# A change to a kernel

A Trainium2 kernel in Tile for eight cores. Each change is traced through the code before it is run; then its result is given, and at the end why.

## The kernel

This version passes the check below. Parts that the changes do not touch are left out, as marked.

~~~python
from concourse import mybir
import concourse.bass as bass
from concourse.masks import make_identity
from concourse.kernels.custom_comms.mesh import (
    tile_mesh_allgather_device,
    tile_mesh_einops_device,
)
G8 = [list(range(8))]
BF = mybir.dt.bfloat16
F32 = mybir.dt.float32
F16 = mybir.dt.float16
I32 = mybir.dt.int32
U32 = mybir.dt.uint32
AF = mybir.ActivationFunctionType
OP = mybir.AluOpType
AX = mybir.AxisListType
CORES = ("core_a", "core_b", "hbm")
RND = 1536.0
EPS = 1e-5
CAP = 321
ISQ = 1.0 / (32.0 ** 0.5)
SLOTS = [(0, 128), (128, 128), (256, 65)]
def input_shard_spec():
    return {
        "x": (CORES, None, None),
        "ctx_1024": (CORES, None, None),
        "L0_ffn_w1": (CORES, None, None),
        "L0_ffn_w2": (CORES, None, None),
    }
PIECES = [(0, 256), (256, 256)]
def layer_norm(nc, sb, x, out, cst, tag, parts=1):
    w = 512 // parts
    st = sb.tile([128, parts, 6], F32, name="ln_st_" + tag)
    mv = sb.tile([128, 2], F32, name="ln_mv_" + tag)
    lv = sb.tile([128, 1], F32, name="ln_lv_" + tag)
    rs = sb.tile([128, 1], F32, name="ln_rs_" + tag)
    for i in range(parts):
        nc.vector.bn_stats(st[:, i, :], x[:, i * w : (i + 1) * w])
    nc.vector.bn_aggr(mv[:], st[:])
    nc.scalar.activation(lv[:], mv[:, 1:2], AF.Ln, bias=cst["eps"][:])
    nc.scalar.activation(rs[:], lv[:], AF.Exp, scale=-0.5)
    nc.vector.tensor_scalar(out=out, in0=x, scalar1=mv[:, 0:1], scalar2=rs[:], op0=OP.subtract, op1=OP.mult)
def all_max(tc, sb, ps, m, cols, cst, tag, warm=None):
    nc = tc.nc
    n, k = m.shape[1], len(cols)
    ag = sb.tile([128, 8, n], F32, name="gm_ag_" + tag)
    tile_mesh_allgather_device(tc, ag[:], m[:], "R p f -> S p R f", replica_groups=G8)
    mr = sb.tile([128, k], F32, name="gm_mr_" + tag)
    dg = sb.tile([128, k, 128], F32, name="gm_dg_" + tag)
    pb = ps.tile([128, k, 128], F32, name="gm_pb_" + tag, tag="tiny", bufs=1)
    for i, (a, b) in enumerate(cols):
        nc.vector.tensor_reduce(out=mr[:, i : i + 1], in_=ag[:, :, a:b], op=OP.max, axis=AX.XY)
    for i in range(k):
        nc.vector.tensor_scalar(out=dg[:, i, :], in0=cst["identf"][:], scalar1=mr[:, i : i + 1], scalar2=None, op0=OP.mult)
        nc.tensor.matmul(pb[:, i, :], lhsT=cst["ones128"][:], rhs=dg[:, i, :], start=True, stop=True)
    return pb
def keep_warm(nc, ps_tile, cst, n):
    for _ in range(n):
        nc.tensor.matmul(ps_tile, lhsT=cst["warm"][:, 0:128], rhs=cst["warm"][:, 0:128], start=True, stop=True, skip_group_check=True)
def constants(nc, cp):
    c = {}
    nc.scalar.preload_act_table_set("natural_log_exp_and_others")
    c["warm"] = cp.tile([128, 512], BF, name="warm")
    nc.vector.memset(c["warm"][:], 0.0)
    c["identf"] = cp.tile([128, 128], F32, name="identf")
    make_identity(nc, c["identf"][:])
    c["eps"] = cp.tile([128, 1], F32, name="eps")
    nc.vector.memset(c["eps"][:], EPS)
    c["rnd"] = cp.tile([128, 1], F32, name="rnd")
    nc.vector.memset(c["rnd"][:], RND)
    c["ones32"] = cp.tile([128, 32], BF, name="ones32")
    nc.vector.memset(c["ones32"][:], 1.0)
    c["ones1"] = cp.tile([1, 128], BF, name="ones1")
    nc.vector.memset(c["ones1"][:], 1.0)
    c["one8"] = cp.tile([128, 8], F32, name="one8")
    nc.vector.memset(c["one8"][:], 1.0)
    c["ident"] = cp.tile([128, 128], BF, name="ident")
    nc.vector.tensor_copy(c["ident"][:], c["identf"][:])
    c["ones128"] = cp.tile([128, 128], F32, name="ones128")
    nc.gpsimd.memset(c["ones128"][:], 1.0)
    c["mask_i"] = cp.tile([128, 128], I32, name="mask_i")
    nc.gpsimd.iota(c["mask_i"][:], pattern=[[-1, 128]], base=128, channel_multiplier=1)
    c["keyrow"] = cp.tile([128, 128], F32, name="keyrow")
    nc.gpsimd.iota(c["keyrow"][:], pattern=[[4, 4], [16, 8], [1, 4]], base=0, channel_multiplier=0, allow_small_or_imprecise_dtypes=True)
    c["slot"] = cp.tile([128, CAP], BF, name="slotiota")
    nc.gpsimd.iota(c["slot"][:], pattern=[[1, CAP]], base=-160, channel_multiplier=0, allow_small_or_imprecise_dtypes=True)
    c["iota8"] = cp.tile([128, 8], F32, name="iota8")
    nc.gpsimd.iota(c["iota8"][:], pattern=[[1, 8]], base=0, channel_multiplier=0, allow_small_or_imprecise_dtypes=True)
    return c
def late_constants(nc, cp, c):
    mi = c["mask_i"]
    nc.vector.tensor_single_scalar(out=mi[:], in_=mi[:], scalar=3, op=OP.bitwise_and)
    mf = cp.tile([128, 128], F32, name="mask_f")
    nc.vector.tensor_copy(mf[:], mi[:])
    c["mk"] = cp.tile([128, 128], BF, name="mk")
    c["mq"] = cp.tile([128, 128], BF, name="mq")
    nc.vector.memset(c["mk"][:], 0.0)
    nc.vector.memset(c["mq"][:], 0.0)
    nc.vector.tensor_scalar(out=c["mk"][0:4, :], in0=mf[0:4, :], scalar1=0.0, scalar2=None, op0=OP.is_equal)
    nc.vector.tensor_scalar(out=c["mq"][0:4, :], in0=mf[0:4, :], scalar1=0.0, scalar2=1e30, op0=OP.is_equal, op1=OP.mult)
    nc.vector.memset(c["mk"][32:33, :], 1.0)
    nc.vector.memset(c["mq"][32:33, :], -1e30)
    kr = c["keyrow"]
    kd = cp.tile([128, 128], F32, name="keydiag")
    nc.vector.tensor_mul(kd[:], kr[:], c["identf"][:])
    kc = cp.tile([128, 1], F32, name="keycol")
    nc.vector.reduce_sum(kc[:], kd[:], axis=AX.X)
    c["before"] = cp.tile([128, 128], BF, name="before")
    nc.vector.tensor_scalar(out=c["before"][:], in0=kr[:], scalar1=kc[:], scalar2=None, op0=OP.is_gt)
def load_my_weights(nc, ins, t, sb, pid):
    t["wn"] = sb.tile([128, 2, 512], BF, name="wn")
    in_w, out_w = ins["L0_attn_in_w"], ins["L0_attn_out_w"]
    nc.sync.dma_start(out=t["wn"][:, 0, :], in_=in_w[bass.ds(pid * 128, 128), :])
    nc.sync.dma_start(out=t["wn"][0:64, 1, :], in_=in_w[bass.ds(pid * 64 + 1024, 64), :])
    nc.sync.dma_start(out=t["wn"][64:128, 1, :], in_=out_w[bass.ds(pid * 64, 64), :])
def load_inputs(tc, ins, kp, sb, pid):
    nc = tc.nc
    t = {}
    def plain(name, shape, src, pool, eng=nc.sync):
        t[name] = pool.tile(shape, BF, name=name)
        eng.dma_start(out=t[name][:], in_=src)
    def trans(name, src, rows, parts, pool):
        t[name] = pool.tile([128, 4, rows], BF, name=name)
        n = rows // parts
        for i in range(parts):
            nc.sync.dma_start_transpose(out=t[name][:, :, i * n : (i + 1) * n], in_=src[i * n : (i + 1) * n, :])
    ctx = ins["ctx_1024"][0]
    plain("x", [128, 512], ins["x"][0], kp, nc.scalar)
    trans("WkT0", ins["L0_xattn_Wk"][0:256, :], 256, 1, sb)
    trans("ctxT0", ctx[0:256, :], 256, 1, sb)
    trans("WkT1", ins["L0_xattn_Wk"][256:512, :], 256, 1, sb)
    trans("ctxT1", ctx[256:512, :], 256, 1, sb)
    trans("WvT", ins["L0_xattn_Wv"][:, :], 512, 1, sb)
    trans("WqT", ins["L0_xattn_Wq"][:, :], 512, 1, sb)
    for c in range(2, 8):
        trans("ctxT%d" % c, ctx[256 * c : 256 * c + 256, :], 256, 1, sb)
        if c == 3:
            load_my_weights(nc, ins, t, sb, pid)
    trans("WoT", ins["L0_xattn_Wo"][:, :], 512, 1, sb)
    plain("rw", [8, 512], ins["L0_ffn_router_w"][:, :], kp)
    plain("ib", [1, 1536], ins["L0_attn_in_b"][:].unsqueeze(0), kp)
    plain("ob", [1, 512], ins["L0_attn_out_b"][:].unsqueeze(0), kp)
    t["w1"] = kp.tile([128, 4, 2048], BF, name="w1")
    t["w2"] = kp.tile([128, 16, 512], BF, name="w2")
    t["w1_src"] = ins["L0_ffn_w1"][0].rearrange("(k p) f -> p k f", p=128)
    t["w2_src"] = ins["L0_ffn_w2"][0].rearrange("(k p) f -> p k f", p=128)
    return t
def cross_attention(tc, t, kp, cp, sb, ps, cst, x1):
    nc = tc.nc
    W = Weights(tc, t, kp, sb, ps, cst)
    KT = [sb.tile([128, 4, 256], BF, name="KT%d" % c) for c in range(8)]
    V = [sb.tile([128, 512], BF, name="V%d" % i) for i in range(16)]
    QT = sb.tile([128, 4, 128], BF, name="QT")
    O = ps.tile([128, 4, 128], F32, name="O")
    den = ps.tile([128, 512], F32, name="den")
    PT, A = {}, {}
    rwT = kp.tile([128, 4, 8], BF, name="rwT")
    xn = sb.tile([128, 512], BF, name="xn")
    layer_norm(nc, sb, t["x"][:], xn[:], cst, "a")
    def k_group(c, gs):
        p = ps.tile([128, 512], F32, name="pk", tag="pj", bufs=2)
        for i, g in enumerate(gs):
            for e in range(4):
                nc.tensor.matmul(p[:, i * 256 : (i + 1) * 256], lhsT=t["WkT%d" % (g // 2)][:, e, g % 2 * 128 : g % 2 * 128 + 128], rhs=t["ctxT%d" % c][:, e, :], start=(e == 0), stop=(e == 3))
        nc.vector.tensor_copy(KT[c][:, gs[0] : gs[-1] + 1, :], p[:, 0 : 256 * len(gs)].rearrange("p (g k) -> p g k", g=len(gs)))
    def v_group(i):
        p = ps.tile([128, 512], F32, name="pv", tag="pj", bufs=2)
        o = (i % 2) * 128
        for e in range(4):
            nc.tensor.matmul(p[:], lhsT=t["ctxT%d" % (i // 2)][:, e, o : o + 128], rhs=t["WvT"][:, e, :], start=(e == 0), stop=(e == 3))
        nc.vector.tensor_copy(V[i][:], p[:])
    def scores(i):
        S = ps.tile([128, 4, 512], F32, name="S")
        o = (i % 2) * 128
        for g in range(4):
            for j in range(4):
                r = slice(32 * j, 32 * j + 32)
                nc.tensor.matmul(S[:, j, g * 128 : (g + 1) * 128], lhsT=KT[i // 2][r, g, o : o + 128], rhs=QT[r, g, :], start=True, stop=True)
        P = sb.tile([128, 4, 512], BF, name="P", bufs=6)
        nc.scalar.activation(P[:], S[:], AF.Exp, scale=ISQ)
        PT[i] = P
        if i % 2 and i < 12:
            A[i // 2] = sb.tile([128, 4, 512], BF, name="A", bufs=3)
            nc.gpsimd.tensor_tensor(out=A[i // 2][:], in0=PT[i - 1][:], in1=P[:], op=OP.add)
    def row_sum(src, first, last):
        for j in range(4):
            nc.tensor.matmul(den[32 * j : 32 * j + 32, :], lhsT=cst["ones32"][:], rhs=src[:, j, :], start=first, stop=last, skip_group_check=True)
    def av(i):
        P = PT[i]
        for g in range(4):
            for j in range(4):
                h = g * 4 + j
                nc.tensor.matmul(O[32 * j : 32 * j + 32, g, :], lhsT=V[i][:, 32 * h : 32 * h + 32], rhs=P[:, j, g * 128 : (g + 1) * 128],
                                 start=(i == 0 and g == 0), stop=(i == 15), skip_group_check=True)
        if i >= 12:
            row_sum(P, False, i == 15)
        if i % 2 and 5 <= i:
            p = (i - 5) // 2
            row_sum(A[p], p == 0, False)
    if True:
        wp = ps.tile([128, 512], F32, name="wp", tag="pj", bufs=2)
        for i in range(10):
            nc.tensor.matmul(wp[:], lhsT=cst["warm"][:, 0:128], rhs=cst["warm"][:], start=True, stop=True)
        k_group(0, (0, 1))
        k_group(0, (2, 3))
        pt = ps.tile([128, 4, 128], BF, name="pt_a", tag="pj", bufs=2)
        for e in range(4):
            nc.tensor.transpose(pt[:, e, :], xn[:, e * 128 : (e + 1) * 128], cst["ident"][:])
        xnT = sb.tile([128, 4, 128], BF, name="xnT")
        nc.vector.tensor_copy(xnT[:], pt[:])
        k_group(1, (0, 1))
        k_group(1, (2, 3))
        v_group(0)
        pq = ps.tile([128, 4, 128], F32, name="pq", tag="pj", bufs=2)
        for g in range(4):
            for e in range(4):
                nc.tensor.matmul(pq[:, g, :], lhsT=t["WqT"][:, e, g * 128 : (g + 1) * 128], rhs=xnT[:, e, :], start=(e == 0), stop=(e == 3))
        nc.vector.tensor_copy(QT[:], pq[:])
        v_group(1)
        work = [("k", c, (g,)) for c in range(2, 8) for g in range(4)]
        order = work[:2]
        for n in range(14):
            order += [("v", n + 2, None)] + work[2 * n + 2 : 2 * n + 4]
        cost = {"k": 1, "v": 2}
        total = sum(cost[k[0]] for k in order[:-1])
        done, adone, vdone, spent = 0, 0, 2, 0
        for i in range(16):
            if i == 3:
                W.max_send()
            scores(i)
            while i < 15 and adone < min(i, vdone - (1 if i < 14 else 0)):
                av(adone)
                adone += 1
            while done < len(order) and (i == 15 or (done < len(order) - 1 and spent < (i + 1) * total / 15)):
                kind, n, gs = order[done]
                if kind == "k":
                    k_group(n, gs)
                else:
                    v_group(n)
                    vdone += 1
                spent += cost[kind]
                done += 1
            if i == 1:
                late_constants(nc, cp, cst)
            if i == 7:
                W.max_spread()
            if i == 8:
                W.max_receive()
            if i == 8:
                prw = ps.tile([128, 4, 8], BF, name="prw", tag="pj", bufs=2)
                for e in range(4):
                    nc.tensor.transpose(prw[:, e, :], t["rw"][:, e * 128 : (e + 1) * 128], cst["ident"][0:8, 0:8])
                nc.vector.tensor_copy(rwT[:], prw[:])
            if i == 10:
                W.quantise()
                W.finish()
        while adone < 16:
            av(adone)
            adone += 1
        wp = ps.tile([128, 512], F32, name="wp", tag="pj", bufs=2)
        keep_warm(nc, wp[:, 0:128], cst, 30)
    lden = sb.tile([128, 512], F32, name="lden")
    rden = sb.tile([128, 512], F32, name="rden")
    nc.scalar.activation(lden[:], den[:], AF.Ln)
    nc.scalar.activation(rden[:], lden[:], AF.Exp, scale=-1.0)
    OT = sb.tile([128, 4, 128], BF, name="OT")
    nc.vector.tensor_tensor(out=OT[:], in0=O[:], in1=rden[:].rearrange("p (g q) -> p g q", g=4), op=OP.mult)
    po = ps.tile([128, 512], F32, name="po", tag="pj", bufs=2)
    for g in range(4):
        nc.tensor.matmul(po[:], lhsT=OT[:, g, :], rhs=t["WoT"][:, g, :], start=(g == 0), stop=(g == 3))
    keep_warm(nc, wp[:, 0:128], cst, 14)
    nc.vector.tensor_tensor(out=x1[:], in0=po[:], in1=t["x"][:], op=OP.add)
    return rwT, W
class Weights:
    def __init__(self, tc, t, kp, sb, ps, cst):
        self.tc, self.t, self.kp, self.sb, self.ps, self.cst = tc, t, kp, sb, ps, cst
        nc = tc.nc
        self.ws = kp.tile([128, 2], F32, name="ws")
        self.wi = kp.tile([128, 2], F32, name="wi")
        self.ws8 = kp.tile([128, 1], F32, name="ws8")
        self.wq = kp.tile([128, 8, 4, 256], BF, name="wq")
        self.brow = kp.tile([1, 1536], BF, name="brow")
    def max_send(self):
        nc, sb, t = self.tc.nc, self.sb, self.t
        wm = sb.tile([128, 2], F32, name="wm")
        for a in range(2):
            nc.vector.tensor_reduce(out=wm[:, a : a + 1], in_=t["wn"][:, a, :], op=OP.max, axis=AX.X, apply_absolute_value=True)
        ag = sb.tile([128, 8, 2], F32, name="wm_ag")
        last = ["WkT0", "WkT1", "WqT", "WvT", "WoT"] + ["ctxT%d" % c for c in range(8)]
        for k, name in enumerate(last):
            nc.gpsimd.tensor_copy(ag[:, k // 2, k % 2 : k % 2 + 1], t[name][:, 3, -1:])
        tile_mesh_allgather_device(self.tc, ag[:], wm[:], "R p f -> S p R f", replica_groups=G8)
        self.ag = ag
    def max_spread(self):
        nc, sb, ag, t = self.tc.nc, self.sb, self.ag, self.t
        mr = sb.tile([128, 2], F32, name="wm_mr")
        nc.vector.tensor_reduce(out=mr[:], in_=ag[:].rearrange("p r f -> p f r"), op=OP.max, axis=AX.X)
        dg = sb.tile([128, 2, 128], F32, name="wm_dg")
        for a in range(2):
            nc.vector.tensor_scalar(out=dg[:, a, :], in0=self.cst["identf"][:], scalar1=mr[:, a : a + 1], scalar2=None, op0=OP.mult)
        self.dg = dg
        for w in ("w1", "w2"):
            nc.vector.tensor_copy(t[w][:, 0, 0:2], mr[:])
            nc.sync.dma_start(out=t[w][:], in_=t[w + "_src"])
    def max_receive(self):
        nc, sb, dg = self.tc.nc, self.sb, self.dg
        pb = self.ps.tile([128, 256], F32, name="wm_pb", tag="pj", bufs=2)
        nc.tensor.matmul(pb[:], lhsT=self.cst["ones128"][:], rhs=dg[:].rearrange("p a q -> p (a q)"), start=True, stop=True)
        mx = sb.tile([128, 2], F32, name="wm_mx")
        nc.vector.tensor_reduce(out=mx[:, 0:1], in_=pb[:, 0:192], op=OP.max, axis=AX.X)
        nc.vector.tensor_reduce(out=mx[:, 1:2], in_=pb[:, 192:256], op=OP.max, axis=AX.X)
        nc.vector.tensor_scalar(out=self.ws[:], in0=mx[:], scalar1=1.0 / 127.0, scalar2=1e-8, op0=OP.mult, op1=OP.max)
        nc.vector.reciprocal(self.wi[:], self.ws[:])
        nc.vector.tensor_scalar(out=self.ws8[:], in0=self.ws[:, 0:1], scalar1=1e8, scalar2=None, op0=OP.mult)
    def quantise(self):
        nc, sb, t = self.tc.nc, self.sb, self.t
        pt = self.ps.tile([128, 4, 2, 128], BF, name="wq_pt", tag="pj", bufs=2)
        for a in range(2):
            for e in range(4):
                nc.tensor.transpose(pt[:, e, a, :], t["wn"][:, a, e * 128 : (e + 1) * 128], self.cst["ident"][:])
        h = sb.tile([128, 4, 256], F16, name="wq_h")
        pv = pt[:].rearrange("p e a i -> p e (a i)")
        for a, b, k in ((0, 192, 0), (192, 256, 1)):
            nc.vector.tensor_scalar(out=h[:, :, a:b], in0=pv[:, :, a:b], scalar1=self.wi[:, k : k + 1], scalar2=RND, op0=OP.mult, op1=OP.add)
        self.mine = sb.tile([128, 1024], BF, name="wq_mine")
        nc.vector.tensor_scalar(out=self.mine[:], in0=h[:].rearrange("p e i -> p (e i)"), scalar1=RND + 127.0, scalar2=RND, op0=OP.min, op1=OP.subtract)
        nc.gpsimd.tensor_scalar(out=self.brow[:], in0=t["ib"][:], scalar1=self.wi[0:1, 0:1], scalar2=None, op0=OP.mult)
    def finish(self):
        tile_mesh_allgather_device(self.tc, self.wq[:].rearrange("p r e i -> p r (e i)"), self.mine[:], "R p f -> S p R f", replica_groups=G8)
    def block(self, w, e, g):
        return self.wq[:, 4 * w + g, e, 0:128]
    def whole(self, w, e):
        return self.wq[:, :, e, 64 * w : 64 * w + 64]
def self_attention(tc, t, W, sb, ps, cst, y1, x2):
    nc = tc.nc
    ws, ws8, brow = W.ws, W.ws8, W.brow
    def tiny(name, dt=F32, n=1):
        return sb.tile([128, n], dt, name=name)
    wt = ps.tile([128, 4, 512], F32, name="wt", tag="SH")
    warm = lambda n: keep_warm(nc, wt[:, 0, 0:128], cst, n)
    m1 = tiny("m1", n=3)
    PX = [ps.tile([128, 512], F32, name="px%d" % w, tag="px%d" % w) for w in range(3)]
    warm(8)
    nc.tensor.matmul(PX[2][:], lhsT=cst["ones1"][:], rhs=brow[:, 1024:1536], start=True, stop=False)
    for w in range(2):
        for g in range(4):
            f0 = w * 512 + g * 128
            nc.tensor.matmul(PX[w][:, g * 128 : (g + 1) * 128], lhsT=brow[:, f0 : f0 + 128], rhs=cst["ones1"][:], start=(g == 0), stop=False, skip_group_check=True)
    warm(36)
    xn = sb.tile([128, 512], BF, name="xn2")
    layer_norm(nc, sb, y1[:], xn[:], cst, "b")
    pt = ps.tile([128, 4, 128], BF, name="pt_b", tag="tiny")
    for e in range(4):
        nc.tensor.transpose(pt[:, e, :], xn[:, e * 128 : (e + 1) * 128], cst["ident"][:])
    warm(6)
    xnT = sb.tile([128, 4, 128], BF, name="xnT2")
    nc.vector.tensor_copy(xnT[:], pt[:])
    for e in range(4):
        nc.tensor.matmul(PX[2][:], lhsT=xnT[:, e, :], rhs=W.whole(2, e), start=False, stop=(e == 3))
    nc.vector.tensor_reduce(out=m1[:, 2:3], in_=PX[2][:], op=OP.max, axis=AX.X, apply_absolute_value=True)
    for w in range(2):
        for g in range(4):
            for e in range(4):
                nc.tensor.matmul(PX[w][:, g * 128 : (g + 1) * 128], lhsT=W.block(w, e, g), rhs=xnT[:, e, :], start=False, stop=(e == 3), skip_group_check=True)
        nc.vector.tensor_reduce(out=m1[:, w : w + 1], in_=PX[w][:], op=OP.max, axis=AX.X, apply_absolute_value=True)
    warm(20)
    c1 = all_max(tc, sb, ps, m1, [(0, 3), (0, 1)], cst, "1")
    warm(36)
    g1, g1q = tiny("g1"), tiny("g1q")
    nc.vector.tensor_reduce(out=g1[:], in_=c1[:, 0, :], op=OP.max, axis=AX.X)
    rg = tiny("rg")
    nc.vector.reciprocal(rg[:], g1[:])
    sxa = tiny("sxa")
    nc.vector.tensor_scalar(out=sxa[:], in0=g1[:], scalar1=ws[:, 0:1], scalar2=1.0 / 127.0, op0=OP.mult, op1=OP.mult)
    r = tiny("r")
    nc.vector.tensor_scalar(out=r[:], in0=rg[:], scalar1=127.0, scalar2=ws8[:], op0=OP.mult, op1=OP.min)
    X16 = sb.tile([128, 3, 512], F16, name="X16")
    XI = sb.tile([128, 3, 512], BF, name="XI")
    nc.scalar.activation(X16[:, 0, :], PX[0][:], AF.Identity, bias=cst["rnd"][:], scale=r[:])
    nc.scalar.activation(X16[:, 1, :], PX[1][:], AF.Identity, bias=cst["rnd"][:], scale=r[:])
    nc.vector.tensor_reduce(out=g1q[:], in_=c1[:, 1, :], op=OP.max, axis=AX.X)
    sx = tiny("sx")
    nc.vector.tensor_scalar(out=sx[:], in0=sxa[:], scalar1=1e-8, scalar2=None, op0=OP.max)
    mq = tiny("mq", F16)
    nc.vector.tensor_scalar(out=mq[:], in0=g1q[:], scalar1=r[:], scalar2=RND, op0=OP.mult, op1=OP.add)
    sxq = tiny("sxq")
    nc.vector.tensor_scalar(out=sxq[:], in0=sx[:], scalar1=ISQ * 1e8, scalar2=None, op0=OP.mult)
# ... lines 388 to 400 left out
    q16 = sb.tile([128, 512], F16, name="q16")
    nc.vector.tensor_scalar(out=q16[:], in0=XI[:, 0, :], scalar1=rat[:], scalar2=RND, op0=OP.mult, op1=OP.add)
    nc.vector.tensor_scalar(out=XI[:, 1, :], in0=X16[:, 1, :], scalar1=RND + 127.0, scalar2=RND, op0=OP.min, op1=OP.subtract)
    QI = sb.tile([128, 512], BF, name="QI")
# ... lines 405 to 409 left out
    S = ps.tile([128, 4, 512], F32, name="S2", tag="SH")
# ... lines 411 to 419 left out
    SM = sb.tile([128, 16, 32], F32, name="SM")
    mxr = tiny("mxr", n=16)
    E = sb.tile([128, 16, 32], BF, name="E")
    sm = tiny("sm", n=16)
    rsm = tiny("rsm", n=16)
    Pn = sb.tile([128, 16, 32], BF, name="Pn")
    PTq = sb.tile([128, 512], BF, name="PTq")
# ... lines 427 to 435 left out
    def norm(hf, eng):
        eng.tensor_tensor(out=Pn[:, hh[hf], :], in0=E[:, hh[hf], :], in1=rsm[:, hh[hf]].unsqueeze(2).to_broadcast([128, 8, 32]), op=OP.mult)
    for hf in range(2):
        nc.vector.reduce_sum(sm[:, hh[hf]], E[:, hh[hf], :], axis=AX.X)
        nc.vector.reciprocal(rsm[:, hh[hf]], sm[:, hh[hf]])
    norm(0, nc.gpsimd)
    norm(1, nc.vector)
    for hf in range(2):
        nc.vector.transpose(PTq[:, 256 * hf : 256 * hf + 256], Pn[:, hh[hf], :].rearrange("p h k -> p (h k)"))
    H = ps.tile([128, 4, 512], F32, name="H2", tag="SH")
    for j in range(4):
        for g in range(4):
            for c in range(4):
                rr = slice(32 * c, 32 * c + 32)
                h = g * 4 + j
                o = (j * 4 + g) * 32
                nc.tensor.matmul(H[32 * j : 32 * j + 32, c, 32 * g : 32 * g + 32], lhsT=XI[rr, 2, 32 * h : 32 * h + 32], rhs=PTq[rr, o : o + 32], start=True, stop=True,
                                 tile_position=(32 * c, 32 * j), skip_group_check=True)
    Hv = H[:, :, 0:128]
    m2 = tiny("m2")
    nc.vector.tensor_reduce(out=m2[:], in_=Hv, op=OP.max, axis=AX.XY, apply_absolute_value=True)
    keep_warm(nc, PX[0][:, 0:128], cst, 18)
    c2 = all_max(tc, sb, ps, m2, [(0, 1)], cst, "2")
    keep_warm(nc, PX[0][:, 0:128], cst, 24)
    g2 = tiny("g2")
    nc.vector.tensor_reduce(out=g2[:], in_=c2[:, 0, :], op=OP.max, axis=AX.X)
    rg2 = tiny("rg2")
    nc.vector.reciprocal(rg2[:], g2[:])
    rh = tiny("rh")
    nc.vector.tensor_scalar(out=rh[:], in0=rg2[:], scalar1=127.0, scalar2=sx8[:], op0=OP.mult, op1=OP.min)
    h16 = sb.tile([128, 4, 4, 32], F16, name="h16")
    h16v, Hq = h16[:], Hv.rearrange("p c (g q) -> p c g q", g=4)
    nc.scalar.activation(h16v[:, 2:4], Hq[:, 2:4], AF.Identity, bias=cst["rnd"][:], scale=rh[:])
    nc.vector.tensor_scalar(out=h16v[:, 0:2], in0=Hq[:, 0:2], scalar1=rh[:], scalar2=RND, op0=OP.mult, op1=OP.add)
    HI = sb.tile([128, 4, 128], BF, name="HI")
    nc.vector.tensor_scalar(out=HI[:].rearrange("p g (c q) -> p g c q", c=4), in0=h16[:].rearrange("p c g q -> p g c q"), scalar1=RND + 127.0, scalar2=RND, op0=OP.min, op1=OP.subtract)
    sh = tiny("sh")
    nc.vector.tensor_scalar(out=sh[:], in0=g2[:], scalar1=sx[:], scalar2=1.0 / 127.0, op0=OP.mult, op1=OP.mult)
    so = tiny("so")
    nc.vector.tensor_scalar(out=so[:], in0=sh[:], scalar1=1e-8, scalar2=ws[:, 1:2], op0=OP.max, op1=OP.mult)
    rso = tiny("rso")
    nc.vector.reciprocal(rso[:], so[:])
    orow = sb.tile([1, 512], BF, name="orow")
    nc.vector.tensor_scalar(out=orow[:], in0=t["ob"][:], scalar1=rso[0:1, :], scalar2=None, op0=OP.mult)
    so8 = tiny("so8")
    nc.vector.tensor_scalar(out=so8[:], in0=so[:], scalar1=1e8, scalar2=None, op0=OP.mult)
    py = [ps.tile([128, 256], F32, name="py%d" % i, tag=("px0", "px2")[i]) for i in range(2)]
    m3 = tiny("m3", n=2)
    for i in range(2):
        cs = slice(4 * i, 4 * i + 4)
        for g in range(4):
            nc.tensor.matmul(py[i][:], lhsT=HI[:, g, :], rhs=W.whole(3, g)[:, cs, :], start=(g == 0), stop=False)
        nc.tensor.matmul(py[i][:], lhsT=cst["ones1"][:], rhs=orow[:, 256 * i : 256 * i + 256], start=False, stop=True)
        nc.vector.tensor_reduce(out=m3[:, i : i + 1], in_=py[i][:], op=OP.max, axis=AX.X, apply_absolute_value=True)
    keep_warm(nc, PX[1][:, 0:128], cst, 18)
    c3 = all_max(tc, sb, ps, m3, [(0, 2)], cst, "3")
    keep_warm(nc, PX[1][:, 0:128], cst, 60)
    g3 = tiny("g3")
    nc.vector.tensor_reduce(out=g3[:], in_=c3[:, 0, :], op=OP.max, axis=AX.X)
    rg3 = tiny("rg3")
    nc.vector.reciprocal(rg3[:], g3[:])
    ry = tiny("ry")
    nc.vector.tensor_scalar(out=ry[:], in0=rg3[:], scalar1=127.0, scalar2=so8[:], op0=OP.mult, op1=OP.min)
    sya = tiny("sya")
    nc.vector.tensor_scalar(out=sya[:], in0=g3[:], scalar1=so[:], scalar2=1.0 / 127.0, op0=OP.mult, op1=OP.mult)
    y16 = sb.tile([128, 512], F16, name="y16")
    YI = sb.tile([128, 512], BF, name="YI")
    a, b = slice(0, 256), slice(256, 512)
    nc.scalar.activation(y16[:, b], py[1][:], AF.Identity, bias=cst["rnd"][:], scale=ry[:])
    nc.vector.tensor_scalar(out=y16[:, a], in0=py[0][:], scalar1=ry[:], scalar2=RND, op0=OP.mult, op1=OP.add)
    sy = tiny("sy")
    nc.vector.tensor_scalar(out=sy[:], in0=sya[:], scalar1=1e-8, scalar2=None, op0=OP.max)
    for h in (a, b):
        nc.vector.tensor_scalar(out=YI[:, h], in0=y16[:, h], scalar1=RND + 127.0, scalar2=RND, op0=OP.min, op1=OP.subtract)
    for h in (a, b):
        nc.vector.scalar_tensor_tensor(out=x2[:, h], in0=YI[:, h], scalar=sy[:], in1=y1[:, h], op0=OP.mult, op1=OP.add)
def route(tc, sb, ps, cst, xf, rwT):
    nc = tc.nc
    pt = ps.tile([128, 4, 128], BF, name="pt_c", tag="m", bufs=4)
    for e in range(4):
        nc.tensor.transpose(pt[:, e, :], xf[:, e * 128 : (e + 1) * 128], cst["ident"][:])
    xfT = sb.tile([128, 4, 128], BF, name="xfT")
    nc.vector.tensor_copy(xfT[:], pt[:])
    pl = ps.tile([128, 8], F32, name="pl", tag="tiny", bufs=1)
    for e in range(4):
        nc.tensor.matmul(pl[:], lhsT=xfT[:, e, :], rhs=rwT[:, e, :], start=(e == 0), stop=(e == 3))
    top = sb.tile([128, 8], F32, name="top")
    nc.vector.max(top[:], pl[:])
    tix = sb.tile([128, 8], U32, name="tix")
    nc.vector.max_index(tix[:], top[:], pl[:])
    tif = sb.tile([128, 2], F32, name="tif")
    nc.vector.tensor_copy(tif[:], tix[:, 0:2])
    o0 = sb.tile([128, 8], F32, name="o0")
    nc.vector.tensor_scalar(out=o0[:], in0=cst["iota8"][:], scalar1=tif[:, 0:1], scalar2=None, op0=OP.is_equal)
    M = sb.tile([128, 8, 1], BF, name="M")
    nc.vector.scalar_tensor_tensor(out=M[:, :, 0], in0=cst["iota8"][:], scalar=tif[:, 1:2], in1=o0[:], op0=OP.is_equal, op1=OP.add)
    return M, (top, tif, o0)
def gates(nc, sb, cst, top, tif, o0):
    nl1 = sb.tile([128, 1], F32, name="nl1")
    nc.vector.tensor_scalar(out=nl1[:], in0=top[:, 0:1], scalar1=-1.0, scalar2=None, op0=OP.mult)
    e2 = sb.tile([128, 1], F32, name="e2")
    nc.scalar.activation(e2[:], top[:, 1:2], AF.Exp, bias=nl1[:])
    sw = sb.tile([128, 1], F32, name="sw")
    nc.scalar.activation(sw[:], e2[:], AF.Silu)
    o1 = sb.tile([128, 8], F32, name="o1")
    nc.vector.tensor_scalar(out=o1[:], in0=cst["iota8"][:], scalar1=tif[:, 1:2], scalar2=None, op0=OP.is_equal)
    dn = sb.tile([128, 1], F32, name="dn")
    nc.vector.tensor_scalar(out=dn[:], in0=e2[:], scalar1=1.0, scalar2=None, op0=OP.add)
    g0 = sb.tile([128, 1], F32, name="g0")
    nc.vector.reciprocal(g0[:], dn[:])
    o2 = sb.tile([128, 8], F32, name="o2")
    nc.vector.scalar_tensor_tensor(out=o2[:], in0=o1[:], scalar=e2[:], in1=o0[:], op0=OP.mult, op1=OP.add)
    G = sb.tile([128, 8], F32, name="G")
    nc.vector.tensor_scalar(out=G[:], in0=o2[:], scalar1=g0[:], scalar2=None, op0=OP.mult)
    return G
def experts(tc, t, sb, ps, cst, rwT, x2, outs):
    nc = tc.nc
    xf = sb.tile([128, 512], BF, name="xf")
    layer_norm(nc, sb, x2[:], xf[:], cst, "c", parts=2)
    XA = [sb.tile([128, 8, 256], BF, name="XA%d" % h) for h in range(2)]
    tile_mesh_allgather_device(tc, XA[0][:], xf[:, 0:256], "R p f -> S p R f", replica_groups=G8, stream="b")
    M, chosen = route(tc, sb, ps, cst, xf, rwT)
    wt = ps.tile([128, 128], F32, name="wt3", tag="dt", bufs=2)
    keep_warm(nc, wt[:], cst, 32)
    MR = sb.tile([128, 8, 1], BF, name="MR")
    tile_mesh_einops_device(tc, MR[:], M[:], rearrange="R p S f -> S p R f", replica_groups=G8)
    tile_mesh_allgather_device(tc, XA[1][:], xf[:, 256:512], "R p f -> S p R f", replica_groups=G8, stream="c")
    res = sb.tile([128, 512], F32, name="res")
    nc.gpsimd.tensor_tensor(out=res[:], in0=x2[:], in1=xf[:], op=OP.add)
    G = gates(nc, sb, cst, *chosen)
    pr = ps.tile([128, 1], F32, name="pr", tag="tiny", bufs=1)
    for r in range(8):
        nc.tensor.matmul(pr[:], lhsT=cst["before"][:], rhs=MR[:, r, :], start=(r == 0), stop=(r == 7))
    keep_warm(nc, wt[:], cst, 12)
    incl = sb.tile([128, 8], F32, name="incl")
    nc.vector.tensor_tensor_scan(incl[:], cst["one8"][:], MR[:, :, 0], 0.0, op0=OP.mult, op1=OP.add)
    off = sb.tile([128, 8], F32, name="off")
    nc.vector.tensor_scalar(out=off[:], in0=MR[:, :, 0], scalar1=-4097.0, scalar2=4096.0 - 160.0, op0=OP.mult, op1=OP.add)
    offi = sb.tile([128, 8], F32, name="offi")
    nc.vector.tensor_tensor(out=offi[:], in0=off[:], in1=incl[:], op=OP.add)
    sl = sb.tile([128, 8], F32, name="sl")
    nc.vector.tensor_scalar(out=sl[:], in0=offi[:], scalar1=pr[:], scalar2=None, op0=OP.add)
    D = [sb.tile([128, CAP], BF, name="D%d" % r) for r in range(8)]
    for r in range(8):
        nc.vector.tensor_scalar(out=D[r][:], in0=cst["slot"][:], scalar1=sl[:, r : r + 1], scalar2=None, op0=OP.is_equal)
    SO = sb.tile([128, 8], F32, name="SO")
    tile_mesh_einops_device(tc, SO[:].unsqueeze(2), sl[:].unsqueeze(2), rearrange="R p S f -> S p R f", replica_groups=G8)
    bufT = [sb.tile([128, CAP], BF, name="bufT%d" % e) for e in range(4)]
    pd = [ps.tile([128, CAP], F32, name="pd%d" % e, tag="m", bufs=4) for e in range(4)]
# ... lines 585 to 590 left out
    hT = [sb.tile([128, CAP], BF, name="hT%d" % f) for f in range(16)]
    Dg = [sb.tile([128, CAP], BF, name="Dg%d" % r) for r in range(8)]
    for r in range(8):
        nc.vector.tensor_scalar(out=Dg[r][:], in0=cst["slot"][:], scalar1=SO[:, r : r + 1], scalar2=G[:, r : r + 1], op0=OP.is_equal, op1=OP.mult)
    for f in range(16):
        ph = ps.tile([128, CAP], F32, name="ph", tag="m", bufs=4)
# ... lines 597 to 599 left out
    DT = sb.tile([128, 3, 1024], BF, name="DT")
    for s, (o, n) in enumerate(SLOTS):
        pdt = ps.tile([128, 1024], BF, name="pdt", tag="dt", bufs=2)
        for r in range(8):
            nc.tensor.transpose(pdt[0:n, r * 128 : (r + 1) * 128], Dg[r][:, o : o + n], cst["ident"][:])
        nc.vector.tensor_copy(DT[0:n, s, :], pdt[0:n, :])
    ov = outs[0].rearrange("l (c b r) d -> c l b r d", c=4, b=4)
    def combine(i, oa, ob, a, w):
        pc = ps.tile([128, w], F32, name="pc", tag="dt", bufs=2)
        for s, (o, n) in enumerate(SLOTS):
            for r in range(8):
                rhs = oa[:, r, s, :] if s < 2 else ob[:, r, :]
                nc.tensor.matmul(pc[:], lhsT=DT[0:n, s, r * 128 : (r + 1) * 128], rhs=rhs, start=(s == 0 and r == 0), stop=(s == 2 and r == 7))
        fin = sb.tile([128, w], BF, name="fin%d" % i)
        nc.vector.tensor_tensor(out=fin[:], in0=pc[:], in1=res[:, a : a + w], op=OP.add)
        FA = sb.tile([128, 8, w], BF, name="FA%d" % i)
        tile_mesh_allgather_device(tc, FA[:], fin[:], "R p f -> S p R f", replica_groups=G8, stream="bc"[i % 2])
        for c in range(4):
            eng = (nc.sync, nc.scalar)[c % 2]
            eng.dma_start(out=ov[c][:, :, :, a : a + w].rearrange("l b r d -> l (b r) d"), in_=FA[32 * c : 32 * c + 32, :, :])
    pend = []
    for i, (a, w) in enumerate(PIECES):
        og = sb.tile([128, 2, w], BF, name="og%d" % i)
        oh = sb.tile([65, w], BF, name="oh%d" % i)
        oa = sb.tile([128, 8, 2, w], BF, name="oa%d" % i)
        ob = sb.tile([65, 8, w], BF, name="ob%d" % i)
        for s, (o, n) in enumerate(SLOTS):
            p2 = ps.tile([128, w], F32, name="p2", tag="m", bufs=4)
            for f in range(16):
                nc.tensor.matmul(p2[0:n, :], lhsT=hT[f][:, o : o + n], rhs=t["w2"][:, f, a : a + w], start=(f == 0), stop=(f == 15))
            nc.vector.tensor_copy(og[:, s, :] if s < 2 else oh[:], p2[0:n, :])
            if s == 1:
                tile_mesh_allgather_device(tc, oa[:].rearrange("p r s f -> p r (s f)"), og[:].rearrange("p s f -> p (s f)"), "R p f -> S p R f", replica_groups=G8)
        tile_mesh_allgather_device(tc, ob[:], oh[:], "R p f -> S p R f", replica_groups=G8, stream="b")
        pend.append((i, oa, ob, a, w))
    for args in pend:
        combine(*args)
def kernel(tc, ins, outs):
    nc = tc.nc
    pid = nc.sync.partition_id()
    ET = mybir.EngineType
    by_hand = lambda: tc.manual_schedule(engines={ET.PE, ET.DVE, ET.Activation, ET.Pool})
    with tc.sbuf_pool(name="const", bufs=1) as cp, tc.sbuf_pool(name="keep", bufs=1) as kp:
        with by_hand():
            cst = constants(nc, cp)
        x1 = kp.tile([128, 512], BF, name="x1")
        with tc.sbuf_pool(name="s1", bufs=1) as sb:
            t = load_inputs(tc, ins, kp, sb, pid)
            with tc.psum_pool(name="ps1", bufs=1) as ps, by_hand():
                rwT, W = cross_attention(tc, t, kp, cp, sb, ps, cst, x1)
        with tc.sbuf_pool(name="s2", bufs=1, reuse_waits="tile") as sb:
            y1 = sb.tile([128, 512], BF, name="y1")
            tile_mesh_einops_device(tc, y1[:], x1[:], rearrange="R (c b S) f -> S (c R b) f", sizes={"c": 4, "b": 4}, replica_groups=G8)
            x2 = sb.tile([128, 512], F32, name="x2")
            with tc.psum_pool(name="ps2", bufs=1, reuse_waits="tile") as ps:
                with by_hand():
                    self_attention(tc, t, W, sb, ps, cst, y1, x2)
            with tc.psum_pool(name="ps3", bufs=1, reuse_waits="tile") as ps:
                with tc.manual_schedule(engines={ET.PE, ET.Pool}):
                    experts(tc, t, sb, ps, cst, rwT, x2, outs)
~~~

## The check

Each version is built for the chip and then run in the instruction-level simulator with its race detector on. The run must end, and the outputs must be finite and agree with the reference within bounds. A version can fail by a data race, a semaphore race, a deadlock, NaN or inf, wrong values, a read of memory that it has not written, or a refusal by the build. The simulator fills memory that was never written with NaN and refuses most reads of bytes that still belong to an earlier tile. Tile gives a tile its slot at its first write; tiles of one tag take their slots in the order in which the code first writes them, while other ready work may be reordered; a deadlock over slots is found when the kernel is built.

## Change 1, to the kernel above

~~~diff
--- before.py
+++ after.py
@@ -17,6 +17,7 @@
 CORES = ("core_a", "core_b", "hbm")
 RND = 1536.0
 EPS = 1e-5
+SUM_MAX = 2.0**40
 CAP = 321
 ISQ = 1.0 / (32.0 ** 0.5)
 SLOTS = [(0, 128), (128, 128), (256, 65)]
@@ -53,7 +54,7 @@
     for i in range(k):
         nc.vector.tensor_scalar(out=dg[:, i, :], in0=cst["identf"][:], scalar1=mr[:, i : i + 1], scalar2=None, op0=OP.mult)
         nc.tensor.matmul(pb[:, i, :], lhsT=cst["ones128"][:], rhs=dg[:, i, :], start=True, stop=True)
-    return pb
+    return pb, ag
 def keep_warm(nc, ps_tile, cst, n):
     for _ in range(n):
         nc.tensor.matmul(ps_tile, lhsT=cst["warm"][:, 0:128], rhs=cst["warm"][:, 0:128], start=True, stop=True, skip_group_check=True)
@@ -145,14 +146,13 @@
     t["w1_src"] = ins["L0_ffn_w1"][0].rearrange("(k p) f -> p k f", p=128)
     t["w2_src"] = ins["L0_ffn_w2"][0].rearrange("(k p) f -> p k f", p=128)
     return t
-def cross_attention(tc, t, kp, cp, sb, ps, cst, x1):
+def cross_attention(tc, t, kp, cp, sb, ps, cst, x1, ext, safe):
     nc = tc.nc
     W = Weights(tc, t, kp, sb, ps, cst)
     KT = [sb.tile([128, 4, 256], BF, name="KT%d" % c) for c in range(8)]
     V = [sb.tile([128, 512], BF, name="V%d" % i) for i in range(16)]
     QT = sb.tile([128, 4, 128], BF, name="QT")
     O = ps.tile([128, 4, 128], F32, name="O")
-    den = ps.tile([128, 512], F32, name="den")
     PT, A = {}, {}
     rwT = kp.tile([128, 4, 8], BF, name="rwT")
     xn = sb.tile([128, 512], BF, name="xn")
@@ -170,7 +170,7 @@
             nc.tensor.matmul(p[:], lhsT=t["ctxT%d" % (i // 2)][:, e, o : o + 128], rhs=t["WvT"][:, e, :], start=(e == 0), stop=(e == 3))
         nc.vector.tensor_copy(V[i][:], p[:])
     def scores(i):
-        S = ps.tile([128, 4, 512], F32, name="S")
+        S = ps.tile([128, 4, 512], F32, name="S", tag="S")
         o = (i % 2) * 128
         for g in range(4):
             for j in range(4):
@@ -180,8 +180,13 @@
         nc.scalar.activation(P[:], S[:], AF.Exp, scale=ISQ)
         PT[i] = P
         if i % 2 and i < 12:
-            A[i // 2] = sb.tile([128, 4, 512], BF, name="A", bufs=3)
+            A[i // 2] = sb.tile([128, 4, 512], BF, name="A", tag="A", bufs=3)
             nc.gpsimd.tensor_tensor(out=A[i // 2][:], in0=PT[i - 1][:], in1=P[:], op=OP.add)
+    def router():
+        prw = ps.tile([128, 4, 8], BF, name="prw", tag="pj", bufs=2)
+        for e in range(4):
+            nc.tensor.transpose(prw[:, e, :], t["rw"][:, e * 128 : (e + 1) * 128], cst["ident"][0:8, 0:8])
+        nc.vector.tensor_copy(rwT[:], prw[:])
     def row_sum(src, first, last):
         for j in range(4):
             nc.tensor.matmul(den[32 * j : 32 * j + 32, :], lhsT=cst["ones32"][:], rhs=src[:, j, :], start=first, stop=last, skip_group_check=True)
@@ -197,26 +202,32 @@
         if i % 2 and 5 <= i:
             p = (i - 5) // 2
             row_sum(A[p], p == 0, False)
-    if True:
-        wp = ps.tile([128, 512], F32, name="wp", tag="pj", bufs=2)
-        for i in range(10):
-            nc.tensor.matmul(wp[:], lhsT=cst["warm"][:, 0:128], rhs=cst["warm"][:], start=True, stop=True)
-        k_group(0, (0, 1))
-        k_group(0, (2, 3))
-        pt = ps.tile([128, 4, 128], BF, name="pt_a", tag="pj", bufs=2)
+    wp = ps.tile([128, 512], F32, name="wp", tag="pj", bufs=2)
+    for i in range(10):
+        nc.tensor.matmul(wp[:], lhsT=cst["warm"][:, 0:128], rhs=cst["warm"][:], start=True, stop=True)
+    k_group(0, (0, 1))
+    k_group(0, (2, 3))
+    pt = ps.tile([128, 4, 128], BF, name="pt_a", tag="pj", bufs=2)
+    for e in range(4):
+        nc.tensor.transpose(pt[:, e, :], xn[:, e * 128 : (e + 1) * 128], cst["ident"][:])
+    xnT = sb.tile([128, 4, 128], BF, name="xnT")
+    nc.vector.tensor_copy(xnT[:], pt[:])
+    k_group(1, (0, 1))
+    k_group(1, (2, 3))
+    v_group(0)
+    pq = ps.tile([128, 4, 128], F32, name="pq", tag="pj", bufs=2)
+    for g in range(4):
         for e in range(4):
-            nc.tensor.transpose(pt[:, e, :], xn[:, e * 128 : (e + 1) * 128], cst["ident"][:])
-        xnT = sb.tile([128, 4, 128], BF, name="xnT")
-        nc.vector.tensor_copy(xnT[:], pt[:])
-        k_group(1, (0, 1))
-        k_group(1, (2, 3))
-        v_group(0)
-        pq = ps.tile([128, 4, 128], F32, name="pq", tag="pj", bufs=2)
-        for g in range(4):
-            for e in range(4):
-                nc.tensor.matmul(pq[:, g, :], lhsT=t["WqT"][:, e, g * 128 : (g + 1) * 128], rhs=xnT[:, e, :], start=(e == 0), stop=(e == 3))
-        nc.vector.tensor_copy(QT[:], pq[:])
-        v_group(1)
+            nc.tensor.matmul(pq[:, g, :], lhsT=t["WqT"][:, e, g * 128 : (g + 1) * 128], rhs=xnT[:, e, :], start=(e == 0), stop=(e == 3))
+    nc.vector.tensor_copy(QT[:], pq[:])
+    v_group(1)
+    OT = sb.tile([128, 4, 128], BF, name="OT")
+    if safe:
+        exact_attention(nc, t, sb, ps, cst, KT, V, QT, O, k_group, v_group, W, lambda: late_constants(nc, cp, cst), router)
+        nc.vector.tensor_copy(OT[:], O[:])
+        nc.vector.memset(ext[:], 1.0)
+    else:
+        den = ps.tile([128, 512], F32, name="den")
         work = [("k", c, (g,)) for c in range(2, 8) for g in range(4)]
         order = work[:2]
         for n in range(14):
@@ -247,10 +258,7 @@
             if i == 8:
                 W.max_receive()
             if i == 8:
-                prw = ps.tile([128, 4, 8], BF, name="prw", tag="pj", bufs=2)
-                for e in range(4):
-                    nc.tensor.transpose(prw[:, e, :], t["rw"][:, e * 128 : (e + 1) * 128], cst["ident"][0:8, 0:8])
-                nc.vector.tensor_copy(rwT[:], prw[:])
+                    router()
             if i == 10:
                 W.quantise()
                 W.finish()
@@ -259,18 +267,59 @@
             adone += 1
         wp = ps.tile([128, 512], F32, name="wp", tag="pj", bufs=2)
         keep_warm(nc, wp[:, 0:128], cst, 30)
-    lden = sb.tile([128, 512], F32, name="lden")
-    rden = sb.tile([128, 512], F32, name="rden")
-    nc.scalar.activation(lden[:], den[:], AF.Ln)
-    nc.scalar.activation(rden[:], lden[:], AF.Exp, scale=-1.0)
-    OT = sb.tile([128, 4, 128], BF, name="OT")
-    nc.vector.tensor_tensor(out=OT[:], in0=O[:], in1=rden[:].rearrange("p (g q) -> p g q", g=4), op=OP.mult)
+        lden = sb.tile([128, 512], F32, name="lden")
+        rden = sb.tile([128, 512], F32, name="rden")
+        nc.scalar.activation(lden[:], den[:], AF.Ln)
+        nc.scalar.activation(rden[:], lden[:], AF.Exp, scale=-1.0)
+        nc.vector.tensor_tensor(out=OT[:], in0=O[:], in1=rden[:].rearrange("p (g q) -> p g q", g=4), op=OP.mult)
     po = ps.tile([128, 512], F32, name="po", tag="pj", bufs=2)
     for g in range(4):
         nc.tensor.matmul(po[:], lhsT=OT[:, g, :], rhs=t["WoT"][:, g, :], start=(g == 0), stop=(g == 3))
-    keep_warm(nc, wp[:, 0:128], cst, 14)
+    if not safe:
+        keep_warm(nc, wp[:, 0:128], cst, 14)
     nc.vector.tensor_tensor(out=x1[:], in0=po[:], in1=t["x"][:], op=OP.add)
+    if not safe:
+        nc.vector.tensor_reduce(out=ext[:, 0:1], in_=den[:], op=OP.max, axis=AX.X)
+        nc.vector.tensor_reduce(out=ext[:, 1:2], in_=den[:], op=OP.min, axis=AX.X)
     return rwT, W
+def exact_attention(nc, t, sb, ps, cst, KT, V, QT, O, k_group, v_group, W, late, router):
+    late()
+    for c in range(2, 8):
+        k_group(c, (0, 1))
+        k_group(c, (2, 3))
+    for i in range(2, 16):
+        v_group(i)
+    router()
+    W.max_send()
+    W.max_spread()
+    W.max_receive()
+    W.quantise()
+    W.finish()
+    for g in range(4):
+        for j in range(4):
+            h, r = 4 * g + j, slice(32 * j, 32 * j + 32)
+            S = ps.tile([128, 4, 512], F32, name="S_rows", tag="S")
+            for c in range(8):
+                nc.tensor.matmul(S[:, c // 2, c % 2 * 256 : c % 2 * 256 + 256], lhsT=QT[r, g, :], rhs=KT[c][r, g, :], start=(c % 2 == 0), stop=True, skip_group_check=True)
+            mx = sb.tile([128, 1], F32, name="row_max", bufs=2)
+            nc.vector.tensor_reduce(out=mx[:], in_=S[:], op=OP.max, axis=AX.XY)
+            nm = sb.tile([128, 1], F32, name="row_nmax", bufs=2)
+            nc.vector.tensor_scalar(out=nm[:], in0=mx[:], scalar1=-ISQ, scalar2=None, op0=OP.mult)
+            P = sb.tile([128, 4, 512], BF, name="P", bufs=6)
+            dn = sb.tile([128, 1], F32, name="row_den", bufs=2)
+            nc.scalar.activation(P[:], S[:], AF.Exp, bias=nm[:], scale=ISQ, accum_out=dn[:])
+            rd = sb.tile([128, 1], F32, name="row_rden", bufs=2)
+            nc.vector.reciprocal(rd[:], dn[:])
+            Pn = sb.tile([128, 4, 512], BF, name="P_rows", tag="A", bufs=3)
+            nc.vector.tensor_scalar(out=Pn[:], in0=P[:], scalar1=rd[:], scalar2=None, op0=OP.mult)
+            PT = sb.tile([128, 16, 128], BF, name="PT_rows", bufs=2)
+            for a in range(4):
+                pt = ps.tile([128, 4, 128], BF, name="pt_rows", tag="pj", bufs=2)
+                for b in range(4):
+                    nc.tensor.transpose(pt[:, b, :], Pn[:, a, b * 128 : (b + 1) * 128], cst["ident"][:])
+                nc.vector.tensor_copy(PT[:, 4 * a : 4 * a + 4, :], pt[:])
+            for i in range(16):
+                nc.tensor.matmul(O[32 * j : 32 * j + 32, g, :], lhsT=V[i][:, 32 * h : 32 * h + 32], rhs=PT[:, i, :], start=(i == 0 and g == 0), stop=(i == 15), skip_group_check=True)
 class Weights:
     def __init__(self, tc, t, kp, sb, ps, cst):
         self.tc, self.t, self.kp, self.sb, self.ps, self.cst = tc, t, kp, sb, ps, cst
@@ -331,14 +380,14 @@
         return self.wq[:, 4 * w + g, e, 0:128]
     def whole(self, w, e):
         return self.wq[:, :, e, 64 * w : 64 * w + 64]
-def self_attention(tc, t, W, sb, ps, cst, y1, x2):
+def self_attention(tc, t, W, sb, ps, cst, y1, x2, ext, flag):
     nc = tc.nc
     ws, ws8, brow = W.ws, W.ws8, W.brow
     def tiny(name, dt=F32, n=1):
         return sb.tile([128, n], dt, name=name)
     wt = ps.tile([128, 4, 512], F32, name="wt", tag="SH")
     warm = lambda n: keep_warm(nc, wt[:, 0, 0:128], cst, n)
-    m1 = tiny("m1", n=3)
+    m1 = tiny("m1", n=4)
     PX = [ps.tile([128, 512], F32, name="px%d" % w, tag="px%d" % w) for w in range(3)]
     warm(8)
     nc.tensor.matmul(PX[2][:], lhsT=cst["ones1"][:], rhs=brow[:, 1024:1536], start=True, stop=False)
@@ -355,6 +404,10 @@
     warm(6)
     xnT = sb.tile([128, 4, 128], BF, name="xnT2")
     nc.vector.tensor_copy(xnT[:], pt[:])
+    nc.vector.reciprocal(ext[:, 1:2], ext[:, 1:2])
+    good = tiny("good")
+    nc.vector.tensor_scalar(out=good[:], in0=ext[:, 0:1], scalar1=ext[:, 1:2], scalar2=SUM_MAX, op0=OP.max, op1=OP.is_le)
+    nc.vector.tensor_scalar(out=m1[:, 3:4], in0=good[:], scalar1=-1.0, scalar2=1.0, op0=OP.mult, op1=OP.add)
     for e in range(4):
         nc.tensor.matmul(PX[2][:], lhsT=xnT[:, e, :], rhs=W.whole(2, e), start=False, stop=(e == 3))
     nc.vector.tensor_reduce(out=m1[:, 2:3], in_=PX[2][:], op=OP.max, axis=AX.X, apply_absolute_value=True)
@@ -364,7 +417,7 @@
                 nc.tensor.matmul(PX[w][:, g * 128 : (g + 1) * 128], lhsT=W.block(w, e, g), rhs=xnT[:, e, :], start=False, stop=(e == 3), skip_group_check=True)
         nc.vector.tensor_reduce(out=m1[:, w : w + 1], in_=PX[w][:], op=OP.max, axis=AX.X, apply_absolute_value=True)
     warm(20)
-    c1 = all_max(tc, sb, ps, m1, [(0, 3), (0, 1)], cst, "1")
+    c1, ag1 = all_max(tc, sb, ps, m1, [(0, 3), (0, 1)], cst, "1")
     warm(36)
     g1, g1q = tiny("g1"), tiny("g1q")
     nc.vector.tensor_reduce(out=g1[:], in_=c1[:, 0, :], op=OP.max, axis=AX.X)
@@ -452,11 +505,17 @@
                 nc.tensor.matmul(H[32 * j : 32 * j + 32, c, 32 * g : 32 * g + 32], lhsT=XI[rr, 2, 32 * h : 32 * h + 32], rhs=PTq[rr, o : o + 32], start=True, stop=True,
                                  tile_position=(32 * c, 32 * j), skip_group_check=True)
     Hv = H[:, :, 0:128]
+    if flag is not None:
+        fl = tiny("fl")
+        nc.vector.tensor_reduce(out=fl[:], in_=ag1[:, :, 3:4], op=OP.max, axis=AX.XY)
+        bad = ps.tile([1, 1], F32, name="bad", tag="px1")
     m2 = tiny("m2")
     nc.vector.tensor_reduce(out=m2[:], in_=Hv, op=OP.max, axis=AX.XY, apply_absolute_value=True)
     keep_warm(nc, PX[0][:, 0:128], cst, 18)
-    c2 = all_max(tc, sb, ps, m2, [(0, 1)], cst, "2")
+    c2, _ = all_max(tc, sb, ps, m2, [(0, 1)], cst, "2")
     keep_warm(nc, PX[0][:, 0:128], cst, 24)
+    if flag is not None:
+        nc.tensor.matmul(bad[:], lhsT=fl[:], rhs=cst["one8"][:, 0:1], start=True, stop=True)
     g2 = tiny("g2")
     nc.vector.tensor_reduce(out=g2[:], in_=c2[:, 0, :], op=OP.max, axis=AX.X)
     rg2 = tiny("rg2")
@@ -479,6 +538,8 @@
     nc.vector.tensor_scalar(out=orow[:], in0=t["ob"][:], scalar1=rso[0:1, :], scalar2=None, op0=OP.mult)
     so8 = tiny("so8")
     nc.vector.tensor_scalar(out=so8[:], in0=so[:], scalar1=1e8, scalar2=None, op0=OP.mult)
+    if flag is not None:
+        nc.vector.tensor_copy(flag[:], bad[:])
     py = [ps.tile([128, 256], F32, name="py%d" % i, tag=("px0", "px2")[i]) for i in range(2)]
     m3 = tiny("m3", n=2)
     for i in range(2):
@@ -488,7 +549,7 @@
         nc.tensor.matmul(py[i][:], lhsT=cst["ones1"][:], rhs=orow[:, 256 * i : 256 * i + 256], start=False, stop=True)
         nc.vector.tensor_reduce(out=m3[:, i : i + 1], in_=py[i][:], op=OP.max, axis=AX.X, apply_absolute_value=True)
     keep_warm(nc, PX[1][:, 0:128], cst, 18)
-    c3 = all_max(tc, sb, ps, m3, [(0, 2)], cst, "3")
+    c3, _ = all_max(tc, sb, ps, m3, [(0, 2)], cst, "3")
     keep_warm(nc, PX[1][:, 0:128], cst, 60)
     g3 = tiny("g3")
     nc.vector.tensor_reduce(out=g3[:], in_=c3[:, 0, :], op=OP.max, axis=AX.X)
@@ -634,7 +695,7 @@
         pend.append((i, oa, ob, a, w))
     for args in pend:
         combine(*args)
-def kernel(tc, ins, outs):
+def run(tc, ins, outs, flag):
     nc = tc.nc
     pid = nc.sync.partition_id()
     ET = mybir.EngineType
@@ -643,17 +704,26 @@
         with by_hand():
             cst = constants(nc, cp)
         x1 = kp.tile([128, 512], BF, name="x1")
+        ext = kp.tile([128, 2], F32, name="ext")
         with tc.sbuf_pool(name="s1", bufs=1) as sb:
             t = load_inputs(tc, ins, kp, sb, pid)
-            with tc.psum_pool(name="ps1", bufs=1) as ps, by_hand():
-                rwT, W = cross_attention(tc, t, kp, cp, sb, ps, cst, x1)
+            with tc.psum_pool(name="ps1", bufs=1, reuse_waits="tile") as ps, by_hand():
+                rwT, W = cross_attention(tc, t, kp, cp, sb, ps, cst, x1, ext, flag is None)
         with tc.sbuf_pool(name="s2", bufs=1, reuse_waits="tile") as sb:
             y1 = sb.tile([128, 512], BF, name="y1")
             tile_mesh_einops_device(tc, y1[:], x1[:], rearrange="R (c b S) f -> S (c R b) f", sizes={"c": 4, "b": 4}, replica_groups=G8)
             x2 = sb.tile([128, 512], F32, name="x2")
             with tc.psum_pool(name="ps2", bufs=1, reuse_waits="tile") as ps:
                 with by_hand():
-                    self_attention(tc, t, W, sb, ps, cst, y1, x2)
+                    self_attention(tc, t, W, sb, ps, cst, y1, x2, ext, flag)
             with tc.psum_pool(name="ps3", bufs=1, reuse_waits="tile") as ps:
                 with tc.manual_schedule(engines={ET.PE, ET.Pool}):
                     experts(tc, t, sb, ps, cst, rwT, x2, outs)
+def kernel(tc, ins, outs):
+    nc = tc.nc
+    with tc.sbuf_pool(name="guard", bufs=1) as gp:
+        flag = gp.tile([1, 1], I32, name="flag")
+        run(tc, ins, outs, flag)
+        redo = nc.values_load(flag[0:1, 0:1], min_val=0, max_val=128)
+    with tc.If(redo > 0):
+        run(tc, ins, outs, None)
~~~

### Trace

1. The diff, hunk by hunk.
 - `SUM_MAX` is a new constant, and `all_max` now returns `pb, ag`.
 - `cross_attention` takes `ext, safe`. `den` moves into the branch that is not safe, `S` and `A` get explicit tags, and `router()` is factored out.
 - The start-up matmuls lose `if True:`, and `OT` moves up. A safe branch calls `exact_attention` and sets `ext` to 1.0; the other branch keeps the old loop.
 - `ext` receives the max and min of `den` when not safe.
 - `exact_attention` is new: tags S, P, A, pj, `PT_rows`, and writes to `O`.
 - `self_attention` widens `m1` to 4 columns, with column 3 derived from `ext`.
 - `fl`, the PSUM tile `bad` (tag `px1`), a matmul into `bad`, and a copy to `flag` are new.
 - `kernel` calls `run` with `flag`, loads `redo`, and calls `run` again under `tc.If(redo > 0)`. Pool `ps1` gets `reuse_waits="tile"`.

2. Who unpacks `all_max`? There are three call sites: `c1, ag1`, `c2, _` and `c3, _`. All three match the new pair. `gm_ag_1` is `[128, 8, 4]` now, since `n = m.shape[1]`. The column list `[(0, 3), (0, 1)]` leaves column 3 out of the scale, so `g1` and `g1q` are unaffected.

3. PSUM banks in `ps1`. Not safe: `O` 1, `S` 4, `pj` 2, `den` 1, in total 8. Safe: `O` 1, tag S 4, `pj` 2, in total 7. The closure `row_sum` names `den`, which is bound only in the else branch; it is called only from `av`, which runs only there. Python binds a closure variable at call time, so this holds.

4. `ext`: written before read? In the first run, `ext[:, 0:1]` and `ext[:, 1:2]` are both written by reductions of `den`, placed after the addition that makes `x1`. `lden` has read `den` by then, and `den` is finished by `row_sum(P, False, i == 15)` at i = 15. The later in-place reciprocal and `good` follow on VectorE with dependencies that Tile tracks. In the second run the memset fills both columns. Operands: fp32 PSUM in, SBUF out, one PSUM tensor input each. `good` takes a `[128, 1]` pointer scalar and an immediate. `m1[:, 3:4]` is written before `all_max` sends `m1`. Legal throughout.

5. Do all cores take the same branch? `fl` is the max over R of column 3 from all eight cores, so it is the same on every core; the matmul with `one8[:, 0:1]` adds 128 partitions. `lhsT=fl` is `[128, 1]` and `rhs` is `[128, 1]`, giving `[1, 1]`. The count is 0 to 128, within `max_val=128`. So the collectives under the `If` would be entered by all cores or none.

6. `exact_attention`, accumulation bits. For head (g, j) = (0, 0), the 16 matmuls into `O[0:32, 0, :]` begin with start at i = 0. For j = 1 to 3 the quadrant changes, and each has its own start at g = 0. At g = 1 start is false. The Trainium skill's page on PSUM states that a start clears the whole bank over the quadrants written, and that a matmul without it overwrites where the bit is clear. Columns 128 to 255 of that quadrant still have clear bits, so i = 0 overwrites and i = 1 to 15 add. The same holds at g = 3. In `S_rows`, c = 0 starts bank 0 and c = 1 fills its other half with the bit clear; c = 7 ends bank 3.

7. Order and slots in the safe branch. `late()` runs first; `W.max_send` through `W.finish` keep their order. `row_max` and its companions have two buffers, and each head's readers are issued before the head after next writes. `P_rows` shares tag A with 4 KiB tiles, as `A` has. New SBUF is about 8 KiB of `PT_rows` against 4 KiB of `lden` and `rden` absent, small growth. Nothing breaks here.

8. Banks and slots in `ps2`. SH has 4, `tiny` 1, and `px0`, `px1`, `px2` 1 each, in total 8. The pool is `bufs=1`, so `bad`, tag `px1`, must take the one slot that `PX[1]` holds. Question: is `PX[1]` finished by the time `bad` is first written?

9. First write of `bad`: `nc.tensor.matmul(bad[:], lhsT=fl[:], ...)`, after `keep_warm(nc, PX[0][:, 0:128], cst, 24)`. Uses of `PX[1]`: the bias matmuls, the block matmuls, the reduction into `m1[:, 1:2]`, the activation into `X16[:, 1, :]`, and, after `py` and `m3`, `keep_warm(nc, PX[1][:, 0:128], cst, 18)` and then `keep_warm(nc, PX[1][:, 0:128], cst, 60)` around `c3`. These last 78 matmuls come later in the code than the matmul into `bad`.

10. Contrast with the other two tags. `py[0]` takes `px0`, whose last user, the 24-matmul `keep_warm`, precedes it; `py[1]` takes `px2`, whose printed users are all earlier. `px1` was the tag left unshared, precisely the one that the late warm-up matmuls still write.

11. Follow the slot. A tile's release depends on all its accessors, so `PX[1]` gives up the slot only after the 60 matmuls following `c3`. The matmul into `bad` needs the slot at its first write. Both are TensorE instructions inside `by_hand()`, whose engine set includes PE, so PE keeps the written order: the `bad` matmul stands ahead of those 78. It waits for the release, and the release waits for instructions behind it on the same engine.

12. Could the later matmuls go first? Even without the fixed order, the 60 come after `c3`, which writes through tag `tiny` and depends on `m3`, and the code order of PE is fixed by the manual schedule. No second slot exists, since the tile call for `bad` gives no `bufs`. Lines 388 to 435 partly left out can only add earlier uses of `PX[1]`; they cannot remove the late ones.

13. Is the branch live? `kernel` passes `flag`, so `if flag is not None` holds in the first `run`, which is traced unconditionally. The cycle exists irrespective of the input data and the value of `redo`.

14. Weighing. Steps 2 to 7 leave no fault. Steps 8 to 13 give a cycle over the single `px1` slot that is present on every schedule and is met when the kernel is built, before any value is computed. The forecast is a deadlock over that slot: `bad` waits for `PX[1]` to be released, and the last users of `PX[1]` are queued behind `bad` on TensorE.

Verdict before the run: it deadlocks (chance of passing: 4 in 100).

### Result

The version deadlocked.

~~~text
concourse.bass_interp.DeadlockException: Deadlock detected!
Tile bad_1768 (needed by I-1826, InstMatmult from kernel.py::518) is waiting for a slot of tag 'px1' of pool 'ps2' (bufs=1); all of that tag's slots are held by px1_1326.
If the tiles on a line above must be live at the same time, raise bufs= for their tag or give some of them another tag.
Core 0, ins I-1848, InstTensorCopy from kernel.py::542 deadlocked waiting for instruction I-1826, InstMatmult from kernel.py::518 to complete in instruction I-1848
Core 0, ins I-1852, InstMatmult from kernel.py::548 deadlocked waiting for instruction I-1826, InstMatmult from kernel.py::518 to start in instruction I-1852
Core 0, ins I-1853, InstMatmult from kernel.py::548 deadlocked waiting for instruction I-1852, InstMatmult from kernel.py::548 to start in instruction I-1853
Core 0, ins I-1854, InstMatmult from kernel.py::548 deadlocked waiting for instruction I-1853, InstMatmult from kernel.py::548 to start in instruction I-1854
Core 0, ins I-1856, InstMatmult from kernel.py::549 deadlocked waiting for instruction I-1855, InstMatmult from kernel.py::548 to start in instruction I-1856
Core 0, ins I-1857, InstTensorReduce from kernel.py::550 deadlocked waiting for instruction I-1856, InstMatmult from kernel.py::549 to complete in instruction I-1857
Core 0, ins I-1857, InstTensorReduce from kernel.py::550 deadlocked waiting for instruction I-1848, InstTensorCopy from kernel.py::542 to start in instruction I-1857
Core 0, ins I-1858, InstMatmult from kernel.py::548 deadlocked waiting for instruction I-1856, InstMatmult from kernel.py::549 to start in instruction I-1858
Core 0, ins I-1859, InstMatmult from kernel.py::548 deadlocked waiting for instruction I-1858, InstMatmult
~~~

## Trying a fix

Step 11 found it: `bad_1768`, first written by I-1826 (line 518), needs the only `px1` slot, held by `px1_1326`, which is `PX[1]`. The rest of the message, cut at I-1859, is work queued behind. The two late `keep_warm` calls need a later tile.

~~~diff
--- before.py
+++ after.py
@@ -549,7 +549,8 @@
         nc.tensor.matmul(py[i][:], lhsT=cst["ones1"][:], rhs=orow[:, 256 * i : 256 * i + 256], start=False, stop=True)
         nc.vector.tensor_reduce(out=m3[:, i : i + 1], in_=py[i][:], op=OP.max, axis=AX.X, apply_absolute_value=True)
-    keep_warm(nc, PX[1][:, 0:128], cst, 18)
+    wl = ps.tile([128, 128], F32, name="wl", tag="px1")
+    keep_warm(nc, wl[:], cst, 18)
     c3, _ = all_max(tc, sb, ps, m3, [(0, 2)], cst, "3")
-    keep_warm(nc, PX[1][:, 0:128], cst, 60)
+    keep_warm(nc, wl[:], cst, 60)
     g3 = tiny("g3")
     nc.vector.tensor_reduce(out=g3[:], in_=c3[:, 0, :], op=OP.max, axis=AX.X)
~~~

`PX[1]` now ends with its printed reads before `bad`, and `wl` is first written after the copy into `flag`, so the order `PX[1]`, `bad`, `wl` has no cycle. PSUM in `ps2` stays at 8 banks. With `flag` None, `wl` simply follows `PX[1]`. The deadlock may have hidden a fault in the second `run` under `tc.If`, whose scheduling and collectives have not yet been shown to build; this is the main risk. Chance of passing: 72 in 100.

The patched version passed the check.

The run confirms that `bad` gets the `px1` slot once the late warm-up matmuls write `wl`, and that both calls of `run` build; it does not show that the safe branch was taken, and the patched version was not run on a chip. The patch cures the fault for the check. `wl` adds one wait, for the copy into `flag`, which the single slot requires; no part of the change is given up.

## Why change 1 failed

The rule is that a slot is freed only when every accessor of its tile is done, a warm-up matmul included, although nothing reads what it writes. It comes from the way Tile forms a tile's release, and `by_hand()` turns the wait into a cycle by keeping PE in written order. Before the change no printed second tile used `px1`, so `PX[1]` could be written late without holding anything up.

On a chip. The build stops while the instructions are being ordered, so no program exists and nothing reaches a chip.

The trace in hindsight. The forecast of the trace was right. Steps 9 and 11 decided it, and they hold.

Step 4 is false in one detail. `row_sum(P, False, i == 15)` does not finish `den`: in `av(15)` the call `row_sum(A[p], p == 0, False)` follows it, with p = 5. The reductions into `ext` come after both, so the conclusion of the step stands.

Step 12 is unsupported in "Even without the fixed order, the 60 come after `c3`". Those matmuls read only `cst["warm"]` and write only `PX[1]`, so no operand ties them to `c3`. The written order that the manual schedule keeps on PE is what holds them behind the matmul into `bad`.

The failing version stopped at the build, so its result tested nothing of how the safe branch runs. The patched version builds that branch and passes, but the result does not say whether `redo` was ever above 0.

To carry over. When a change puts a new tile on an existing single-slot PSUM tag, look at every access of the tile that holds the slot, warm-up matmuls included. If one of them is held behind the new tile's first write, by the kept order of the same engine or by a dependency, the slot never frees.
